# A change to a kernel

A Trainium2 kernel in raw Bass. Each change is traced through the code before it is run; then its result is given, and at the end why.

## The reference

~~~python
import numpy as np
import jax
import jax.numpy as jnp
def _softmax(x, axis=-1):
    return jax.nn.softmax(x, axis=axis)
def _gelu(x):
    return jax.nn.gelu(x, approximate=True)
def _silu(x):
    return jax.nn.silu(x)
def _sigmoid(x):
    return jax.nn.sigmoid(x)
def _layernorm(x, axis=-1, eps=1e-05):
    m = jnp.mean(x, axis=axis, keepdims=True)
    v = jnp.var(x, axis=axis, keepdims=True)
    return (x - m) / jnp.sqrt(v + eps)
def _scatter_add(tgt, idx, src, axis=0):
    return tgt.at[idx].add(src)
def _segment_sum(src, seg, n):
    return jax.ops.segment_sum(src, seg, n)
kernel_name = 'mk_flamingo_gated_d1_seqx_r8_892359'
def setup_inputs(seed: int=0):
    np.random.seed(seed)
    _w = jnp.asarray
    def _rec_inputs():
        import jax
        import jax.numpy as jnp
        _rk = jax.random.key(seed)
        x = 0.5 + 0.2887 * jax.random.normal(jax.random.fold_in(_rk, 1), (4, 256, 256), jnp.float32)
        _lenS = 256 - jax.random.randint(jax.random.fold_in(_rk, 7), (4,), 0, max(1, 256 // 4) + 1, jnp.int32)
        _lenS2 = 256 - jax.random.randint(jax.random.fold_in(_rk, 8), (4,), 0, max(1, 256 // 4) + 1, jnp.int32)
        _ctx_512P = jax.random.normal(jax.random.fold_in(_rk, 11), (4, 16, 64), jnp.float32)
        _ctx_512c = jax.random.dirichlet(jax.random.fold_in(_rk, 511), 0.3 * jnp.ones((16,), jnp.float32), (4, 256))
        _ctx_512t = jnp.einsum('bsk,bkd->bsd', _ctx_512c, _ctx_512P)
        _ctx_512t = _ctx_512t * jax.lax.rsqrt(jnp.mean(jnp.square(_ctx_512t)) + 1e-12) * 0.953939
        ctx_512 = 7.22013e-05 + 1.00017 * (_ctx_512t + 0.3 * jax.random.normal(jax.random.fold_in(_rk, 611), (4, 256, 64), jnp.float32))
        _g = jax.random.normal(jax.random.fold_in(_rk, 9001), (2, 1), jnp.float32)
        _g = jnp.sign(_g) * jnp.maximum(jnp.abs(_g), 1.0) + (_g == 0) * 1.0
        g_xattn = _g[0]
        g_ffn = _g[1]
        return (x, ctx_512, g_xattn, g_ffn)
    x, ctx_512, g_xattn, g_ffn = _rec_inputs()
    def _L0_xattn_setup():
        import jax, jax.numpy as jnp
        import numpy as np
        P_ASEM = 0.6
        key = jax.random.key(seed)
        k1, k2, k3 = jax.random.split(key, 3)
        B, N, D = (8, 256, 64)
        x = jax.random.normal(k1, (B, N, D), dtype=jnp.float32)
        adj = jax.random.uniform(k2, (B, N, N), dtype=jnp.float32)
        bound = 1.0 / np.sqrt(2 * D)
        W = jax.random.uniform(k3, (1, 2 * D), dtype=jnp.float32, minval=-bound, maxval=bound)
        b = jnp.zeros((1,), dtype=jnp.float32)
        return {'x': x, 'adj': adj, 'W': W, 'b': b}
    _L0_xattn_all = _L0_xattn_setup()
    _L0_xattn_in = {k: v for k, v in _L0_xattn_all.items() if k in ('W', 'b')}
    del _L0_xattn_all
    def _L0_ffn_setup():
        import jax, jax.numpy as jnp
        import numpy as np
        H = 256
        M = 176
        E = 32
        TOPK = 6
        G = 8
        TOPK_G = 4
        SH = 2
        B, S = (1, 128)
        key = jax.random.key(seed)
        ks = jax.random.split(key, 9)
        sc = 0.02
        return {'x': jax.random.normal(ks[0], (B, S, H), dtype=jnp.float32), 'w_router': jax.random.normal(ks[1], (H, E), dtype=jnp.float32) * sc, 'corr_bias': jax.random.normal(ks[2], (E,), dtype=jnp.float32) * 0.1, 'gate_w': jax.random.normal(ks[3], (E, H, M), dtype=jnp.float32) * sc, 'up_w': jax.random.normal(ks[4], (E, H, M), dtype=jnp.float32) * sc, 'down_w': jax.random.normal(ks[5], (E, M, H), dtype=jnp.float32) * sc, 'sh_gate_w': jax.random.normal(ks[6], (H, M * SH), dtype=jnp.float32) * sc, 'sh_up_w': jax.random.normal(ks[7], (H, M * SH), dtype=jnp.float32) * sc, 'sh_down_w': jax.random.normal(ks[8], (M * SH, H), dtype=jnp.float32) * sc}
    _L0_ffn_all = _L0_ffn_setup()
    _L0_ffn_in = {k: v for k, v in _L0_ffn_all.items() if k in ('w_router', 'corr_bias', 'gate_w', 'up_w', 'down_w', 'sh_gate_w', 'sh_up_w', 'sh_down_w')}
    del _L0_ffn_all
    return {'x': x, 'ctx_512': ctx_512, 'g_xattn': g_xattn, 'g_ffn': g_ffn, 'L0_xattn_W': _L0_xattn_in['W'], 'L0_xattn_b': _L0_xattn_in['b'], 'L0_ffn_w_router': _L0_ffn_in['w_router'], 'L0_ffn_corr_bias': _L0_ffn_in['corr_bias'], 'L0_ffn_gate_w': _L0_ffn_in['gate_w'], 'L0_ffn_up_w': _L0_ffn_in['up_w'], 'L0_ffn_down_w': _L0_ffn_in['down_w'], 'L0_ffn_sh_gate_w': _L0_ffn_in['sh_gate_w'], 'L0_ffn_sh_up_w': _L0_ffn_in['sh_up_w'], 'L0_ffn_sh_down_w': _L0_ffn_in['sh_down_w']}
def reference(x, ctx_512, g_xattn, g_ffn, L0_xattn_W, L0_xattn_b, L0_ffn_w_router, L0_ffn_corr_bias, L0_ffn_gate_w, L0_ffn_up_w, L0_ffn_down_w, L0_ffn_sh_gate_w, L0_ffn_sh_up_w, L0_ffn_sh_down_w):
    import jax
    import jax.numpy as jnp
    def _L0_xattn_ref(x, adj, W, b):
        import jax, jax.numpy as jnp
        import numpy as np
        P_ASEM = 0.6
        D = x.shape[-1]
        Wi = W[:, :D]
        Wj = W[:, D:]
        si = jnp.einsum('bnd,d->bn', x, Wi[0])
        sj = jnp.einsum('bnd,d->bn', x, Wj[0])
        xij = jax.nn.sigmoid(si[:, :, None] + sj[:, None, :] + b[0])
        return P_ASEM * xij + (1.0 - P_ASEM) * adj
    def _L0_ffn_ref(x, w_router, corr_bias, gate_w, up_w, down_w, sh_gate_w, sh_up_w, sh_down_w):
        import jax, jax.numpy as jnp
        import numpy as np
        H = 256
        M = 176
        E = 32
        TOPK = 6
        G = 8
        TOPK_G = 4
        SH = 2
        B, S = (1, 128)
        b, s, h = x.shape
        xf = x.reshape(-1, h)
        T = xf.shape[0]
        logits = xf @ w_router
        scores = jax.nn.sigmoid(logits)
        sfc = scores + corr_bias
        grp = sfc.reshape(T, G, E // G)
        top2, _ = jax.lax.top_k(grp, 2)
        group_scores = top2.sum(-1)
        _, gidx = jax.lax.top_k(group_scores, TOPK_G)
        group_mask = jax.nn.one_hot(gidx, G, dtype=jnp.float32).sum(axis=1) > 0
        score_mask = jnp.repeat(group_mask, E // G, axis=1)
        masked = jnp.where(score_mask, sfc, -jnp.inf)
        _, topk_idx = jax.lax.top_k(masked, TOPK)
        topk_w = jnp.take_along_axis(scores, topk_idx, axis=1)
        combine = jnp.zeros((T, E), dtype=x.dtype).at[jnp.arange(T)[:, None], topk_idx].add(topk_w)
        g = jnp.einsum('th,ehm->etm', xf, gate_w)
        u = jnp.einsum('th,ehm->etm', xf, up_w)
        eo = jnp.einsum('etm,emh->eth', jax.nn.silu(g) * u, down_w)
        routed = jnp.einsum('te,eth->th', combine, eo)
        shared = jax.nn.silu(xf @ sh_gate_w) * (xf @ sh_up_w) @ sh_down_w
        return (routed + shared).reshape(b, s, h)
    x = x + jnp.tanh(g_xattn[0]) * _L0_xattn_ref(ctx_512, _layernorm(x, axis=-1), L0_xattn_W, L0_xattn_b)
    x = x + jnp.tanh(g_ffn[0]) * _L0_ffn_ref(_layernorm(x, axis=-1), L0_ffn_w_router, L0_ffn_corr_bias, L0_ffn_gate_w, L0_ffn_up_w, L0_ffn_down_w, L0_ffn_sh_gate_w, L0_ffn_sh_up_w, L0_ffn_sh_down_w)
    return x
_drawn_inputs = setup_inputs
def setup_inputs(seed=0):
    import zlib
    import numpy as np
    out = dict(_drawn_inputs(seed))
    spreads = {}
    factors = {'L0_ffn_w_router': 4.16,
     'L0_ffn_corr_bias': 3.511,
     'L0_ffn_gate_w': 2.938,
     'L0_ffn_up_w': 2.907,
     'L0_ffn_down_w': 2.915,
     'L0_ffn_sh_gate_w': 2.894,
     'L0_ffn_sh_up_w': 2.829,
     'L0_ffn_sh_down_w': 2.845}
    for name, (base, spread) in spreads.items():
        noise = np.random.default_rng([zlib.crc32(name.encode()), seed]).standard_normal(out[name].shape)
        drawn = base * np.exp(spread * noise) if base else spread * noise
        out[name] = jnp.asarray(drawn.astype(out[name].dtype))
    for name, factor in factors.items():
        out[name] = (out[name] * factor).astype(out[name].dtype)
    return out
~~~

## The kernel

This version passes the check below. Parts that the changes do not touch are left out, as marked.

~~~python
from contextlib import ExitStack
import concourse.bass as bass
from concourse import mybir
F32 = mybir.dt.float32
BF16 = mybir.dt.bfloat16
I32 = mybir.dt.int32
ALU = mybir.AluOpType
ACT = mybir.ActivationFunctionType
P = 128
P_ASEM = 0.6
EPS = 1e-5
TOPK = 6
GROUPS = 8
TOPK_GROUPS = 4
RING = 4
ABSENT = -3.0e38
CHOSEN = 3.0e38
BARRED = -1.0e30
def gated_xattn_moe(nc, x, ctx, g_xattn, g_ffn, w_adj, b_adj, w_router, corr_bias, gate_w, up_w, down_w,
                    sh_gate_w, sh_up_w, sh_down_w, out):
    B, N, H = x.shape
    D = ctx.shape[2]
    E, _, M = gate_w.shape
    T = B * N
    J = T // P
    HALVES = N // P
    K = H // P
    M2 = M - P
    SH = sh_gate_w.shape[1] // M
    PER = E // GROUPS
    PAIRS = T * TOPK
    TILES = (PAIRS - E) // P + E
    FULL, REST = TILES // RING, TILES % RING
    ROW = H + E + 1
    REGION = T + P
    IDLE = E * REGION
    GROUP = J // B
    PLACED = [range(0, GROUP), range(GROUP, 2 * GROUP), range(2 * GROUP, J)]
    SUMS = 2
    FIRST = E * 5 // 8
    LATE = 1 + (E - FIRST) // RING
    PAD_TURN = 7
    ACT_PADS = 12
    TABLE_TURN = 6
    UNITS = J * SH
    with ExitStack() as stack:
        def sb(name, shape, dt=F32):
            return stack.enter_context(nc.sbuf_tensor(name, shape, dt))
        def bank(name):
            return stack.enter_context(nc.psum_tensor(name, [P, 512], F32))
        def sem(name):
            return stack.enter_context(nc.semaphore(name))
        rows_dram = nc.dram_tensor("rows_dram", [IDLE + P, ROW], F32, kind="Internal").ap()
        sums_dram = [nc.dram_tensor(f"sum{i}_dram", [T + P, H], F32, kind="Internal").ap() for i in range(SUMS)]
        wgu = sb("wgu", [P, E, K, 2 * M])
        wd0 = sb("wd0", [P, E, H])
        wd1 = sb("wd1", [M2, E, H])
        sgu = sb("sgu", [P, SH, K, 2 * M])
        sd0 = sb("sd0", [P, SH, H])
        sd1 = sb("sd1", [M2, SH, H])
        xs = sb("xs", [P, J, H])
        rows = sb("rows", [P, J, ROW])
        xn = rows[:, :, 0:H]
        comb = rows[:, :, H:H + E]
        xnT = sb("xnT", [P, K, T])
        ctxT = xnT[0:D, 0, :]
        ident = sb("ident", [P, P])
        before = sb("before", [P, P], BF16)
        ones = sb("ones", [P, P], BF16)
        pad_rows = sb("pad_rows", [P, ROW])
# ... lines 71 to 78 left out
        tg = sb("tg", [P, 2])
# ... lines 80 to 82 left out
        stats = sb("stats", [P, J, 6])
        mv = sb("mv", [P, J, 2])
        rstd = sb("rstd", [P, J])
        rstd2 = sb("rstd2", [P, J])
        power = sb("power", [P, J])
        xa = sb("xa", [P, J])
        xc = sb("xc", [P, J])
        sib = sb("sib", [P, J])
        scores = sb("scores", [P, J, E])
        gkey = sb("gkey", [P, J, GROUPS + 8 - TOPK_GROUPS])
        gmark = sb("gmark", [P, J, GROUPS + 8 - TOPK_GROUPS])
        best = sb("best", [P, J, 8])
        key = sb("key", [P, J, E + 8 - TOPK])
        mark = sb("mark", [P, J, E + 8 - TOPK])
        chosen = sb("chosen", [P, J, E])
        chosen_b = sb("chosen_b", [P, J, E], BF16)
        cnt_i = sb("cnt_i", [P, 2, E], I32)
        ntile = sb("ntile", [P, E])
        tend = sb("tend", [P, E])
        tbase = sb("tbase", [P, E])
        zero_e = sb("zero_e", [P, E])
        row_i = sb("row_i", [P, J, 8], I32)
        past = sb("past", [P, E])
        cur = sb("cur", [P, E])
        tile_of = sb("tile_of", [P, 2])
        used = sb("used", [P, 1])
        tiles = sb("tiles", [2, P], I32)
        LEAST = -(-(E - REST) // RING) - 1
        round_ends = sb("round_ends", [1, FULL - 2])
        round_ends_i = sb("round_ends_i", [1, FULL - 2], I32)
        round_is = sb("round_is", [1, FULL - 2])
        last_f = sb("last_f", [1, 1])
        last_i = sb("last_i", [1, 1], I32)
        pad_at = sb("pad_at", [1, E], I32)
        idx = sb("idx", [P, RING], I32)
        wt = sb("wt", [P, RING])
        sg = sb("sg", [P, 2, M])
        h = sb("h", [P, 2, M])
        hT = sb("hT", [P, 2, 2, P])
        work = sb("work", [P, 4, H])
        rows_flat = rows[:, :, :].rearrange("p j c -> p (j c)")
        xg = rows_flat[:, 0:RING * ROW].rearrange("p (s c) -> p s c", s=RING)
        xT = rows_flat[:, RING * ROW:RING * ROW + 2 * H].rearrange("p (s k t) -> p s k t", s=2, k=K)
        sums = [w.rearrange("p (j c) -> p j c", c=H) for w in
                (rows_flat[:, 0:J * H], xnT[:, :, :].rearrange("p k t -> p (k t)"))]
        LAST_SUM = (TILES - 1) % SUMS
        ends = [(1 - LAST_SUM, sums[0]), (LAST_SUM, sums[1])]
        ctx_sb = work[:, 0:2, :].rearrange("p a (b d) -> p (a b) d", d=D)
        sig = work[:, 0:4, :]
        y = xnT[:, :, :].rearrange("p k t -> p (k t)")[:, 0:RING * H].rearrange("p (s c) -> p s c", s=RING)
        sfc = comb
        scoresT = hT[0:E, :, :, :].rearrange("p a k t -> p (a k t)")[:, 0:GROUP * P]
        pair = chosen[:, :, :].rearrange("p j e -> p (j e)").rearrange("p (a b) -> p a b", a=4)
        pX = [bank(f"pX{i}") for i in range(2)]
        pG = [bank(f"pG{i}") for i in range(2)]
        pH = [bank(f"pH{i}") for i in range(2)]
        pY = [bank(f"pY{i}") for i in range(2)]
        sj_banks = [pG[0], pG[1], pY[0], pY[1]]
        xn_banks = [pX[0], pX[1], pG[0], pG[1]]
        si_bank, logit_bank, score_bank = pH[0], pH[0], pH[1]
        pos_banks = [pY[0], pY[1], pX[1]]
        count_bank, table_bank = pX[0], pX[1]
        s_xin = [sem(f"s_xin{b}") for b in range(B)]
        s_ctx, s_wadj, s_gates, s_cb, s_wr = (sem(n) for n in ("s_ctx", "s_wadj", "s_gates", "s_cb", "s_wr"))
        s_shw, s_expw = sem("s_shw"), [sem("s_expw0"), sem("s_expw1")]
        s_const, s_clear = sem("s_const"), sem("s_clear")
        s_dve = sem("s_dve")
        s_pool = sem("s_pool")
        s_table = sem("s_table")
        s_tanh, s_ctxT, s_ctxTc, s_wide, s_sj, s_sib = (sem(n) for n in
            ("s_tanh", "s_ctxT", "s_ctxTc", "s_wide", "s_sj", "s_sib"))
        s_var, s_rstd, s_sig, s_x1 = sem("s_var"), sem("s_rstd"), sem("s_sig"), sem("s_x1")
        s_xn, s_xnT, s_xnTc, s_logit, s_scoreT, s_scored, s_score = (sem(n) for n in
            ("s_xn", "s_xnT", "s_xnTc", "s_logit", "s_scoreT", "s_scored", "s_score"))
        s_chosen, s_pos, s_count, s_slot, s_tile_of, s_tableT, s_tiles, s_pad_at = (sem(n) for n in
            ("s_chosen", "s_pos", "s_count", "s_slot", "s_tile_of", "s_tableT", "s_tiles", "s_pad_at"))
        s_pads, s_scat = sem("s_pads"), sem("s_scat")
        s_gu, s_silu, s_h, s_hT, s_hTc, s_y, s_yc = (sem(n) for n in
            ("s_gu", "s_silu", "s_h", "s_hT", "s_hTc", "s_y", "s_yc"))
        s_xT, s_xTc, s_taken = sem("s_xT"), sem("s_xTc"), sem("s_taken")
        s_go, s_passed = sem("s_go"), sem("s_passed")
        s_load = [sem(f"s_load{i}") for i in range(RING)]
        s_add = [sem(f"s_add{i}") for i in range(RING)]
        s_sums = [[sem(f"s_sum{i}_{b}") for b in range(B)] for i in range(SUMS)]
        s_fin, s_out = sem("s_fin"), sem("s_out")
        x_rows = x.rearrange("b (h p) c -> p (b h) c", p=P)
        out_rows = out.rearrange("b (h p) c -> p (b h) c", p=P)
        block = stack.enter_context(nc.Block())
        def load_last(eng):
            return eng.value_load(last_i[0:1, 0:1], min_val=LEAST - 1, max_val=FULL - 2) + 1
        def load_expert_weights(eng, n):
            e = n // 4 * 4
            if n % 4 < 2:
                w, cols = ((gate_w, slice(0, M)), (up_w, slice(M, 2 * M)))[n % 4]
                ins = eng.dma_start(wgu[:, e:e + 4, :, cols].rearrange("p e k m -> p (e k) m"),
                                    w[e:e + 4].rearrange("e (k p) m -> p (e k) m", p=P))
            elif n % 4 == 2:
                ins = eng.dma_start(wd0[:, e:e + 4, :], down_w[e:e + 4, 0:P, :].rearrange("e p c -> p e c"))
            else:
                ins = eng.dma_start(wd1[:, e:e + 4, :], down_w[e:e + 4, P:M, :].rearrange("e p c -> p e c"))
            ins.then_inc(s_expw[0 if e < FIRST else 1], 16)
        @block.sync
        def _(sp):
            sp.dma_start(ctx_sb, ctx.rearrange("b (h p) d -> p (b h) d", p=P)).then_inc(s_ctx, 16)
            for b in range(B):
                sp.dma_start(xs[:, b * HALVES:(b + 1) * HALVES, :],
                             x_rows[:, b * HALVES:(b + 1) * HALVES, :]).then_inc(s_xin[b], 16)
            sp.dma_start(gates[:, 0:1], g_xattn.partition_broadcast(P)).then_inc(s_gates, 16)
            sp.dma_start(gates[:, 1:2], g_ffn.partition_broadcast(P)).then_inc(s_gates, 16)
# ... lines 192 to 200 left out
            for n in range(FIRST):
                load_expert_weights(sp, n)
            sp.wait_ge(s_const, 4)
            sp.dma_start(rows_dram[IDLE:IDLE + P, :], pad_rows[:, :]).then_inc(s_pads, 16)
            sp.wait_ge(s_pad_at, 1)
            with sp.Fori(0, (E - ACT_PADS) // 4) as q:
                for i in range(4):
                    at = sp.value_load(pad_at[0:1, bass.ds(q * 4 + i, 1)], min_val=0, max_val=IDLE - P)
                    sp.dma_start(rows_dram[bass.ds(at, P), :], pad_rows[:, :]).then_inc(s_pads, 16)
            sp.wait_ge(s_tiles, 1)
            last = load_last(sp)
            def row_of(t):
                return sp.value_load(tiles[1:2, bass.ds(t, 1)], min_val=0, max_val=IDLE)
            first_row = row_of(0)
            sp.wait_ge(s_pads, 16 * (E + 1))
            sp.wait_ge(s_scat, 16 * J * TOPK)
            def load(t, s, at=None):
                at = row_of(t) if at is None else at
                sp.dma_start(xg[:, s, :], rows_dram[bass.ds(at, P), :]).then_inc(s_load[s], 16)
            def reload(i, s):
                t = i * RING + s
                sp.wait_ge(s_xT, t - (RING - 1))
                sp.wait_ge(s_taken, t - (RING - 1))
                load(t, s)
            load(0, 0, first_row)
# ... lines 226 to 228 left out
                for s in range(RING):
                    reload(i, s)
                    load_expert_weights(sp, FIRST + (i - 1) * RING + s)
            with sp.Fori(LATE, FULL) as i:
                with sp.If(i < last + 1):
                    for s in range(RING):
                        reload(i, s)
            for s in range(REST):
                reload(last + 1, s)
            sp.wait_ge(s_taken, last * RING + (RING + REST))
            sp.sem_inc(s_passed, 1)
            sp.wait_ge(s_xTc, last * RING + (RING + REST))
            sp.sem_inc(s_passed, 1)
            for i, into in ends:
                for s in range(i, RING, SUMS):
                    sp.wait_ge(s_add[s], (last + (2 if s < REST else 1)) * 16)
                    sp.sem_inc(s_passed, 1)
                for b in range(B):
                    js = slice(b * HALVES, (b + 1) * HALVES)
                    sp.dma_start(into[:, js, :],
                                 sums_dram[i][0:T, :].rearrange("(j p) c -> p j c", p=P)[:, js, :]).then_inc(s_sums[i][b], 16)
            for b in range(B):
                sp.wait_ge(s_fin, b + 1)
                sp.dma_start(out_rows[:, b * HALVES:(b + 1) * HALVES, :],
                             xs[:, b * HALVES:(b + 1) * HALVES, :]).then_inc(s_out, 16)
            sp.wait_ge(s_out, 16 * B)
        @block.gpsimd
        def _(pool):
            made = [0]
            def chain(ins):
                made[0] += 1
                ins.then_inc(s_pool, 1)
                pool.wait_ge(s_pool, made[0])
            chain(pool.memset(ident[:, :], 0.0))
            pool.affine_select(out=ident[:, :], in_=ident[:, :], compare_op=ALU.not_equal, fill=1.0,
                               base=0, pattern=[[-1, P]], channel_multiplier=1).then_inc(s_const, 1)
            pool.memset(power[:, :], -0.5)
            pool.memset(ones[:, :], 1.0).then_inc(s_const, 1)
            chain(pool.memset(before[:, :], 0.0))
            chain(pool.affine_select(out=before[:, :], in_=before[:, :], compare_op=ALU.is_ge, fill=1.0,
                                     base=0, pattern=[[-1, P]], channel_multiplier=1))
            pool.iota(part_i[:, :], pattern=[[0, 1]], base=0, channel_multiplier=1)
            chain(pool.iota(region_i[:, :], pattern=[[REGION, E]], base=1, channel_multiplier=0))
            chain(pool.iota(round_ends_i[:, :], pattern=[[RING, FULL - 2]], base=2 * RING + REST, channel_multiplier=0))
            pool.tensor_copy(round_ends[:, :], round_ends_i[:, :])
            pool.tensor_copy(region[:, :], region_i[:, :])
            pool.tensor_copy(part_f[:, :], part_i[:, :])
            pool.iota(rows[:, :, H + E:ROW].bitcast(I32).rearrange("p j o -> p (j o)"), pattern=[[P, J]], base=0,
                      channel_multiplier=1).then_inc(s_const, 1)
            chain(pool.memset(pad_rows[:, :], 0.0))
            chain(pool.iota(pad_rows[:, H + E:ROW].bitcast(I32), pattern=[[0, 1]], base=T, channel_multiplier=1))
            pool.sem_inc(s_const, 1)
            pool.wait_ge(s_var, 1)
            pool.tensor_tensor(out=rstd[:, :], in0=rstd[:, :], in1=power[:, :], op=ALU.pow).then_inc(s_rstd, 1)
            def second_rstd(b):
                g = slice(b * GROUP, (b + 1) * GROUP)
                pool.wait_ge(s_var, b + 2)
                pool.tensor_tensor(out=rstd2[:, g], in0=rstd2[:, g], in1=power[:, g], op=ALU.pow).then_inc(s_rstd, 1)
            for b in range(2):
                second_rstd(b)
            for i in range(SUMS):
                pool.dma_start(sums_dram[i].rearrange("(j p) c -> p j c", p=P),
                               pad_rows[:, 0:H].unsqueeze(1).to_broadcast([P, J + 1, H])).then_inc(s_clear, 16)
            for j in range(J):
                pool.wait_ge(s_slot, 1 + [j in js for js in PLACED].index(True))
                for k in range(TOPK):
                    pool.indirect_dma_start(rows_dram[:, :], bass.IndirectOffsetOnAxis(ap=row_i[:, j, k:k + 1], axis=0),
                                            rows[:, j, :], None).then_inc(s_scat, 16)
                    if j == 0 and k in (0, 2):
                        second_rstd(2 + k // 2)
            pool.wait_ge(s_tiles, 1)
            pool.wait_ge(s_clear, 16 * SUMS)
            def turn(i, s, first=False):
                t = i * RING + s
                if not first or s >= SUMS:
                    pool.wait_ge(s_add[(s - SUMS) % RING], 16 * i + (16 if s >= SUMS else 0))
                pool.wait_ge(s_yc, t + (J + 1))
                pool.sem_inc(s_go, 1)
                pool.indirect_dma_start(sums_dram[s % SUMS][:, :], bass.IndirectOffsetOnAxis(ap=idx[:, s:s + 1], axis=0),
                                        y[:, s, :], None, compute_op=ALU.add).then_inc(s_add[s], 16)
            for s in range(RING):
                turn(0, s, first=True)
            last = load_last(pool)
            with pool.Fori(1, FULL) as i:
                with pool.If(i < last + 1):
                    for s in range(RING):
                        turn(i, s)
            for s in range(REST):
                turn(last + 1, s)
        @block.scalar
        def _(act):
            for c in range(2):
                act.dma_start(wij[:, c:c + 1], w_adj[:, c * D:(c + 1) * D].rearrange("o d -> d o")).then_inc(s_wadj, 16)
            act.wait_ge(s_wadj, 32)
            nc.scalar.activation(tg[0:D, :], wij[:, :], ACT.Sigmoid).then_inc(s_table, 1)
            act.wait_ge(s_table, 1)
            for c in range(2):
                act.wait_ge(s_ctxT, c + 1)
                nc.scalar.activation(ctxT[:, c * 512:(c + 1) * 512], pX[c][0:D, :], ACT.Copy).then_inc(s_ctxTc, 1)
            act.wait_ge(s_gates, 48)
            nc.scalar.activation(tg[:, :], gates[:, :], ACT.Tanh).then_inc(s_tanh, 1)
            act.wait_ge(s_sib, 1)
            def sigmoid(j):
                nc.scalar.activation(xs[:, j, :], xs[:, j, :], ACT.Identity, scale=xa[:, j:j + 1],
                                     bias=xc[:, j:j + 1]).then_inc(s_sig, 1)
                if j % HALVES == 0:
                    act.wait_ge(s_sj, j // HALVES + 2)
                if j >= 4:
                    act.wait_ge(s_x1, j - 3)
                nc.scalar.activation(sig[:, j % 4, :], sj_banks[j // HALVES][:, 0:N], ACT.Sigmoid,
                                     bias=sib[:, j:j + 1]).then_inc(s_sig, 1)
            def copy_xnT(b):
                for j in range(b * GROUP, (b + 1) * GROUP):
                    act.wait_ge(s_xnT, j + 1)
                    nc.scalar.activation(xnT[:, :, j * P:(j + 1) * P],
                                         xn_banks[j % 4][:, 0:K * P].rearrange("p (k t) -> p k t", k=K),
                                         ACT.Copy).then_inc(s_xnTc, 1)
            def score(b):
                act.wait_ge(s_logit, b + 1)
                nc.scalar.activation(scoresT[:, :], logit_bank[0:E, 0:GROUP * P], ACT.Sigmoid).then_inc(s_scoreT, 1)
            def copy_score(b):
                act.wait_ge(s_scored, b + 1)
                nc.scalar.activation(scores[:, b * GROUP:(b + 1) * GROUP, :].rearrange("p j e -> p (j e)"),
                                     score_bank[:, 0:GROUP * E], ACT.Copy).then_inc(s_score, 1)
# ... lines 353 to 368 left out
            def silu(n, par):
                act.wait_ge(s_gu, n + 1)
                nc.scalar.activation(sg[:, par, :], pG[par][:, 0:M], ACT.Silu).then_inc(s_silu, 1)
            for n in range(UNITS):
                silu(n, n % 2)
                first = E - ACT_PADS + 2 * (n - PAD_TURN)
                for e in range(first, min(first + 2, E)) if n >= PAD_TURN else ():
                    act.wait_ge(s_pad_at, 1)
                    at = act.value_load(pad_at[0:1, e:e + 1], min_val=0, max_val=IDLE - P)
                    act.dma_start(rows_dram[bass.ds(at, P), :], pad_rows[:, :]).then_inc(s_pads, 16)
            def copy_xT(t, par):
                act.wait_ge(s_xT, t + 1)
                nc.scalar.activation(xT[:, par, :, :].rearrange("p k t -> p (k t)"), pX[par][:, 0:K * P],
                                     ACT.Copy).then_inc(s_xTc, 1)
            def scale_y(t, s, reused, i):
                act.wait_ge(s_y, t + (J + 1))
                act.wait_ge(s_taken, t + 1)
                if reused:
                    act.wait_ge(s_add[s], i * 16)
                nc.scalar.activation(y[:, s, :], pY[s % 2][:, 0:H], ACT.Copy, scale=wt[:, s:s + 1]).then_inc(s_yc, 1)
            act.wait_ge(s_tiles, 1)
            copy_xT(0, 0)
            copy_xT(1, 1)
            silu(UNITS, 0)
            def turn(i, s, left=RING, before=2):
                t = i * RING + s
                if left > 2:
                    copy_xT(t + 2, s % 2)
                if left > 1:
                    silu(t + (UNITS + 1), (s + 1) % 2)
                if s:
                    scale_y(t - 1, s - 1, before > 0, i)
                elif before:
                    scale_y(t - 1, RING - 1, before > 1, i - 1)
# ... lines 403 to 464 left out
            def gate_up(n, par, left, w):
                for k in range(K):
                    ins = nc.tensor.matmul(pG[par][:, 0:2 * M], left(k), w(k), start=(k == 0), stop=(k == K - 1))
                ins.then_inc(s_gu, 1)
            def turn_h(n, par):
                pe.wait_ge(s_h, n + 1)
                nc.tensor.transpose(pH[par][:, 0:P], h[:, par, 0:P], ident[:, :])
                nc.tensor.transpose(pH[par][0:M2, P:2 * P], h[:, par, P:M], ident[:, :]).then_inc(s_hT, 1)
            def down(n, par, bank, w0, w1, start, stop):
                nc.tensor.matmul(bank[:, 0:H], hT[:, par, 0, :], w0, start=start, stop=False)
                ins = nc.tensor.matmul(bank[:, 0:H], hT[0:M2, par, 1, :], w1, start=False, stop=stop)
                if stop:
                    ins.then_inc(s_y, 1)
            def shared_gate_up(n):
                gate_up(n, n % 2, lambda k: xnT[:, k, (n // SH) * P:(n // SH + 1) * P], lambda k: sgu[:, n % SH, k, :])
            def shared_down(n):
                j, part = n // SH, n % SH
                if part == 0 and j >= 2:
                    pe.wait_ge(s_yc, j - 1)
                down(n, n % 2, pY[j % 2], sd0[:, part, :], sd1[:, part, :], part == 0, part == SH - 1)
            def shared_turn(n):
                if n + 1 < UNITS:
                    shared_gate_up(n + 1)
                turn_h(n, n % 2)
                if n:
                    shared_down(n - 1)
# ... lines 491 to 516 left out
            def transpose_x(s, rounds, par):
                pe.wait_ge(s_load[s], 16 * rounds)
                for k in range(K):
                    ins = nc.tensor.transpose(pX[par][:, k * P:(k + 1) * P], xg[:, s, k * P:(k + 1) * P], ident[:, :])
                ins.then_inc(s_xT, 1)
            def routed_gate_up(t, par, e):
                pe.wait_ge(s_xTc, t + 1)
                gate_up(None, par, lambda k: xT[:, par, k, :], lambda k: wgu[:, bass.ds(e, 1), k, :])
            pe.wait_ge(s_expw[0], 16 * FIRST)
            def look_up(t):
                return pe.value_load(tiles[0:1, bass.ds(t, 1)], min_val=0, max_val=E - 1)
# ... lines 528 to 531 left out
            def routed_down(t, par, e):
                down(t + UNITS, par, pY[par], wd0[:, bass.ds(e, 1), :], wd1[:, bass.ds(e, 1), :], True, True)
# ... lines 534 to 566 left out
        def _(dve):
            made = [0]
            V = nc.vector
            def link(ins):
                made[0] += 1
                ins.then_inc(s_dve, 1)
                dve.wait_ge(s_dve, made[0])
# ... lines 574 to 578 left out
            for j in range(J):
                if j % HALVES == 0:
                    dve.wait_ge(s_xin[j // HALVES], 16)
                ins = V.bn_stats(stats[:, j, :], xs[:, j, :])
            link(ins)
            for j in range(J):
                ins = V.bn_aggr(mv[:, j, :], stats[:, j, :])
            link(ins)
            V.tensor_scalar(rstd[:, :], mv[:, :, 1], EPS, None, ALU.add).then_inc(s_var, 1)
            dve.wait_ge(s_tanh, 1)
            V.tensor_scalar(kx[:, 0:1], tg[:, 0:1], 1.0 - P_ASEM, None, ALU.mult)
            link(V.tensor_scalar(kx[:, 1:2], tg[:, 0:1], P_ASEM, None, ALU.mult))
            dve.wait_ge(s_rstd, 1)
            link(V.tensor_scalar(xa[:, :], rstd[:, :], kx[:, 0:1], None, ALU.mult))
            link(V.scalar_tensor_tensor(xc[:, :], mv[:, :, 0], -1.0, xa[:, :], op0=ALU.mult, op1=ALU.mult))
            link(V.tensor_scalar(xa[:, :], xa[:, :], 1.0, None, ALU.add))
            dve.wait_ge(s_gates, 48)
            dve.wait_ge(s_sj, 1)
            V.tensor_scalar(sib[:, :], si_bank[:, 0:J], badj[:, 0:1], None, ALU.add).then_inc(s_sib, 1)
            def norm_group(b):
                dve.wait_ge(s_rstd, b + 2)
                for j in range(b * GROUP, (b + 1) * GROUP):
                    V.tensor_scalar(xn[:, j, :], xs[:, j, :], mv[:, j, 0:1], rstd2[:, j:j + 1],
                                    ALU.subtract, ALU.mult).then_inc(s_xn, 1)
            def mix_group(b):
                for j in range(b * GROUP, (b + 1) * GROUP):
                    dve.wait_ge(s_sig, 2 * j + 2)
                    V.scalar_tensor_tensor(xs[:, j, :], sig[:, j % 4, :], kx[:, 1:2], xs[:, j, :],
                                           op0=ALU.mult, op1=ALU.add).then_inc(s_x1, 1)
            def measure_group(b):
                js = range(b * GROUP, (b + 1) * GROUP)
                dve.wait_ge(s_x1, js.stop)
                for j in js:
                    ins = V.bn_stats(stats[:, j, :], xs[:, j, :])
                link(ins)
                for j in js:
                    ins = V.bn_aggr(mv[:, j, :], stats[:, j, :])
                link(ins)
                V.tensor_scalar(rstd2[:, js.start:js.stop], mv[:, js.start:js.stop, 1], EPS, None, ALU.add).then_inc(s_var, 1)
            mix_group(0)
            measure_group(0)
# ... lines 620 to 622 left out
            norm_group(1)
            dve.wait_ge(s_cb, 16)
            dve.wait_ge(s_const, 4)
            def choose(js, marks, keys, n, top):
                for j in js:
                    ins = V.max(best[:, j, :], keys[:, j, 0:n])
                link(ins)
                link(V.memset(best[:, js.start:js.stop, top:8], ABSENT))
                for j in js:
                    ins = V.match_replace(out=marks[:, j, :], in_to_replace=best[:, j, :], in_values=keys[:, j, :],
                                          imm_value=CHOSEN)
                link(ins)
            def choose_groups(b):
                js = PLACED[b]
                many = len(js)
                g = slice(js.start, js.stop)
                dve.wait_ge(s_score, js.stop // GROUP)
                link(V.tensor_tensor(sfc[:, g, :], scores[:, g, :],
                                     cb[:, :].unsqueeze(1).to_broadcast([P, many, E]), ALU.add))
# ... lines 642 to 654 left out
            def choose_experts(b):
                js = PLACED[b]
                g = slice(js.start, js.stop)
                link(V.tensor_scalar(gmark[:, g, 0:GROUPS], gmark[:, g, 0:GROUPS], CHOSEN, BARRED, ALU.is_lt, ALU.mult))
                for j in js:
                    ins = V.tensor_tensor(key[:, j, 0:E].rearrange("p (g e) -> p g e", e=PER),
                                          sfc[:, j, :].rearrange("p (g e) -> p g e", e=PER),
                                          gmark[:, j, 0:GROUPS].unsqueeze(2).to_broadcast([P, GROUPS, PER]), ALU.add)
                link(ins)
                choose(js, mark, key, E, TOPK)
                V.tensor_scalar(chosen_b[:, g, :], mark[:, g, 0:E], CHOSEN, None, ALU.is_equal).then_inc(s_chosen, 1)
                link(V.tensor_scalar(chosen[:, g, :], mark[:, g, 0:E], CHOSEN, None, ALU.is_equal))
                V.scalar_tensor_tensor(comb[:, g, :], scores[:, g, :], tg[:, 1:2], chosen[:, g, :],
                                       op0=ALU.mult, op1=ALU.mult)
            def choose_rows(b):
                js = PLACED[b]
                many = len(js)
                g = slice(js.start, js.stop)
                dve.wait_ge(s_pos, b + 1)
                link(V.tensor_tensor(mark[:, g, 0:E], pos_banks[b][:, 0:many * E].rearrange("p (j e) -> p j e", e=E),
                                     region[:, :].unsqueeze(1).to_broadcast([P, many, E]), ALU.add))
                link(V.tensor_tensor(mark[:, g, 0:E], mark[:, g, 0:E], chosen[:, g, :], ALU.mult))
                for j in js:
                    ins = V.max(best[:, j, :], mark[:, j, 0:E])
                link(ins)
                V.tensor_scalar(row_i[:, g, :], best[:, g, :], -1.0, None, ALU.add).then_inc(s_slot, 1)
            def gate(n, par):
                dve.wait_ge(s_silu, n + 1)
                V.tensor_tensor(h[:, par, :], sg[:, par, :], pG[par][:, M:2 * M], ALU.mult).then_inc(s_h, 1)
            def copy_hT(n, par):
                dve.wait_ge(s_hT, n + 1)
                V.tensor_copy(hT[:, par, 0, :], pH[par][:, 0:P])
                V.tensor_copy(hT[0:M2, par, 1, :], pH[par][0:M2, P:2 * P]).then_inc(s_hTc, 1)
            def shared_out(j):
                dve.wait_ge(s_y, j + 1)
                V.scalar_tensor_tensor(xs[:, j, :], pY[j % 2][:, 0:H], tg[:, 1:2], xs[:, j, :],
                                       op0=ALU.mult, op1=ALU.add).then_inc(s_yc, 1)
            def shared_turn(n):
                copy_hT(n, n % 2)
                if n + 1 < UNITS:
                    gate(n + 1, (n + 1) % 2)
                if n >= SH + 1 and (n - 1) % SH == 0:
                    shared_out((n - 1) // SH - 1)
# ... lines 698 to 715 left out
            choose_rows(2)
            dve.wait_ge(s_count, 1)
            link(V.tensor_copy(ntile[:, :], count_bank[:, 0:E]))
            V.scalar_tensor_tensor(pad_at[0:1, :], ntile[0:1, :], -1.0, region[0:1, :],
                                   op0=ALU.add, op1=ALU.add).then_inc(s_pad_at, 1)
            for n in range(3, TABLE_TURN - 2):
                shared_turn(n)
# ... lines 723 to 741 left out
            link(V.scalar_tensor_tensor(tile_of[:, 1:2], used[:, :], part_f[:, 0:1], tile_of[:, 1:2],
                                        op0=ALU.mult, op1=ALU.add))
            V.tensor_scalar(tile_of[:, 1:2], tile_of[:, 1:2], float(IDLE), None, ALU.add).then_inc(s_tile_of, 1)
            for n in range(TABLE_TURN - 1, TABLE_TURN + 1):
                shared_turn(n)
            dve.wait_ge(s_tableT, 1)
            V.tensor_copy(tiles[:, :], table_bank[0:2, 0:P]).then_inc(s_tiles, 1)
            dve.wait_ge(s_tiles, 1)
            for n in range(TABLE_TURN + 1, UNITS):
                shared_turn(n)
            shared_out(J - 1)
            def take(t, s, rounds, used=True):
                e = dve.value_load(tiles[0:1, bass.ds(t, 1)], min_val=0, max_val=E - 1)
                dve.wait_ge(s_load[s], 16 * rounds)
                V.tensor_copy(wt[:, s:s + 1], xg[:, s, bass.ds(e + H, 1)])
                if used:
                    dve.wait_ge(s_add[s], 16 * rounds - 16)
                V.tensor_copy(idx[:, s:s + 1], xg[:, s, H + E:ROW].bitcast(I32)).then_inc(s_taken, 1)
            take(0, 0, 1, used=False)
            gate(UNITS, 0)
            def turn(i, s, left=RING, first=False):
                t = i * RING + s
                copy_hT(t + UNITS, s % 2)
                if left > 1:
                    gate(t + (UNITS + 1), (s + 1) % 2)
                if left > 1:
                    take(t + 1, (s + 1) % RING, i + (s + 1) // RING + 1, used=not first or s + 1 >= RING)
            for s in range(RING):
                turn(0, s, first=True)
            last = load_last(dve)
            with dve.Fori(1, FULL - 1) as i:
                with dve.If(i < last):
                    for s in range(RING):
                        turn(i, s)
            for n in range(RING + REST):
                turn(last + n // RING, n % RING, RING + REST - n)
            for i, routed in ends:
                for b in range(B):
                    js = slice(b * HALVES, (b + 1) * HALVES)
                    dve.wait_ge(s_sums[i][b], 16)
                    ins = V.tensor_tensor(xs[:, js, :], xs[:, js, :], routed[:, js, :], ALU.add)
                    if i == LAST_SUM:
                        ins.then_inc(s_fin, 1)
                if i != LAST_SUM:
                    link(ins)
_INS = ['x', 'ctx_512', 'g_xattn', 'g_ffn', 'L0_xattn_W', 'L0_xattn_b', 'L0_ffn_w_router', 'L0_ffn_corr_bias',
        'L0_ffn_gate_w', 'L0_ffn_up_w', 'L0_ffn_down_w', 'L0_ffn_sh_gate_w', 'L0_ffn_sh_up_w', 'L0_ffn_sh_down_w']
_OUTS = [((4, 256, 256), 'float32')]
def kernel(**inputs):
    import numpy as _np
    import concourse.bacc as _bacc
    from concourse import mybir as _mybir
    from concourse.bass_utils import run_bass_kernel_spmd as _run
    nc = _bacc.Bacc("TRN2", target_bir_lowering=False, num_devices=1)
    arrays, args = {}, []
    for name in _INS:
        a = _np.ascontiguousarray(inputs[name])
        arrays[f"in_{name}_dram"] = a
        args.append(nc.dram_tensor(f"in_{name}_dram", a.shape, _mybir.dt.from_np(a.dtype), kind="ExternalInput").ap())
    for i, (shape, dtype) in enumerate(_OUTS):
        dt = _mybir.dt.from_np(_np.dtype(dtype))
        args.append(nc.dram_tensor(f"out_{i}_dram", shape, dt, kind="ExternalOutput").ap())
# ... lines 804 to 808 left out
~~~

## The check

Each version is built for the chip and then run in the instruction-level simulator with its race detector on. The run must end, and the outputs must be finite and agree with the reference within bounds. A version can fail by a data race, a semaphore race, a deadlock, NaN or inf, wrong values, a read of memory that it has not written, or a refusal by the build. The simulator fills memory that was never written with NaN and refuses most reads of bytes that still belong to an earlier tile.

## Change 1, to the kernel above

~~~diff
--- before.py
+++ after.py
@@ -31,12 +31,12 @@
     PAIRS = T * TOPK
     TILES = (PAIRS - E) // P + E
     FULL, REST = TILES // RING, TILES % RING
-    ROW = H + E + 1
+    ROW = H + 2 * E
     REGION = T + P
     IDLE = E * REGION
     GROUP = J // B
     PLACED = [range(0, GROUP), range(GROUP, 2 * GROUP), range(2 * GROUP, J)]
-    SUMS = 2
+    SPARE = T * TOPK
     FIRST = E * 5 // 8
     LATE = 1 + (E - FIRST) // RING
     PAD_TURN = 7
@@ -51,10 +51,11 @@
         def sem(name):
             return stack.enter_context(nc.semaphore(name))
         rows_dram = nc.dram_tensor("rows_dram", [IDLE + P, ROW], F32, kind="Internal").ap()
-        sums_dram = [nc.dram_tensor(f"sum{i}_dram", [T + P, H], F32, kind="Internal").ap() for i in range(SUMS)]
+        picks_dram = nc.dram_tensor("picks_dram", [SPARE + P, H], F32, kind="Internal").ap()
         wgu = sb("wgu", [P, E, K, 2 * M])
         wd0 = sb("wd0", [P, E, H])
-        wd1 = sb("wd1", [M2, E, H])
+        wd1_all = sb("wd1_all", [P, E, H])
+        wd1 = wd1_all[0:M2, :, :]
         sgu = sb("sgu", [P, SH, K, 2 * M])
         sd0 = sb("sd0", [P, SH, H])
         sd1 = sb("sd1", [M2, SH, H])
@@ -89,12 +90,15 @@
         xc = sb("xc", [P, J])
         sib = sb("sib", [P, J])
         scores = sb("scores", [P, J, E])
+        nth = scores
         gkey = sb("gkey", [P, J, GROUPS + 8 - TOPK_GROUPS])
         gmark = sb("gmark", [P, J, GROUPS + 8 - TOPK_GROUPS])
         best = sb("best", [P, J, 8])
         key = sb("key", [P, J, E + 8 - TOPK])
         mark = sb("mark", [P, J, E + 8 - TOPK])
         chosen = sb("chosen", [P, J, E])
+        pick_base = sb("pick_base", [P, J])
+        pick_base_i = sb("pick_base_i", [P, J], I32)
         chosen_b = sb("chosen_b", [P, J, E], BF16)
         cnt_i = sb("cnt_i", [P, 2, E], I32)
         ntile = sb("ntile", [P, E])
@@ -119,14 +123,12 @@
         sg = sb("sg", [P, 2, M])
         h = sb("h", [P, 2, M])
         hT = sb("hT", [P, 2, 2, P])
-        work = sb("work", [P, 4, H])
+        work = wd1_all[:, E - 4:E, :]
         rows_flat = rows[:, :, :].rearrange("p j c -> p (j c)")
         xg = rows_flat[:, 0:RING * ROW].rearrange("p (s c) -> p s c", s=RING)
         xT = rows_flat[:, RING * ROW:RING * ROW + 2 * H].rearrange("p (s k t) -> p s k t", s=2, k=K)
-        sums = [w.rearrange("p (j c) -> p j c", c=H) for w in
-                (rows_flat[:, 0:J * H], xnT[:, :, :].rearrange("p k t -> p (k t)"))]
-        LAST_SUM = (TILES - 1) % SUMS
-        ends = [(1 - LAST_SUM, sums[0]), (LAST_SUM, sums[1])]
+        picks = wgu[:, :, :, :].rearrange("p e k m -> p (e k m)")[:, 0:TOPK * J * H].rearrange(
+            "p (r j c) -> p r j c", r=TOPK, j=J)
         ctx_sb = work[:, 0:2, :].rearrange("p a (b d) -> p (a b) d", d=D)
         sig = work[:, 0:4, :]
         y = xnT[:, :, :].rearrange("p k t -> p (k t)")[:, 0:RING * H].rearrange("p (s c) -> p s c", s=RING)
@@ -145,7 +147,7 @@
         s_xin = [sem(f"s_xin{b}") for b in range(B)]
         s_ctx, s_wadj, s_gates, s_cb, s_wr = (sem(n) for n in ("s_ctx", "s_wadj", "s_gates", "s_cb", "s_wr"))
         s_shw, s_expw = sem("s_shw"), [sem("s_expw0"), sem("s_expw1")]
-        s_const, s_clear = sem("s_const"), sem("s_clear")
+        s_const = sem("s_const")
         s_dve = sem("s_dve")
         s_pool = sem("s_pool")
         s_table = sem("s_table")
@@ -163,7 +165,7 @@
         s_go, s_passed = sem("s_go"), sem("s_passed")
         s_load = [sem(f"s_load{i}") for i in range(RING)]
         s_add = [sem(f"s_add{i}") for i in range(RING)]
-        s_sums = [[sem(f"s_sum{i}_{b}") for b in range(B)] for i in range(SUMS)]
+        s_picks = [sem(f"s_pick{r}") for r in range(TOPK)]
         s_fin, s_out = sem("s_fin"), sem("s_out")
         x_rows = x.rearrange("b (h p) c -> p (b h) c", p=P)
         out_rows = out.rearrange("b (h p) c -> p (b h) c", p=P)
@@ -235,18 +237,14 @@
                         reload(i, s)
             for s in range(REST):
                 reload(last + 1, s)
-            sp.wait_ge(s_taken, last * RING + (RING + REST))
+            sp.wait_ge(s_gu, last * RING + (RING + REST + UNITS))
             sp.sem_inc(s_passed, 1)
-            sp.wait_ge(s_xTc, last * RING + (RING + REST))
-            sp.sem_inc(s_passed, 1)
-            for i, into in ends:
-                for s in range(i, RING, SUMS):
-                    sp.wait_ge(s_add[s], (last + (2 if s < REST else 1)) * 16)
-                    sp.sem_inc(s_passed, 1)
-                for b in range(B):
-                    js = slice(b * HALVES, (b + 1) * HALVES)
-                    sp.dma_start(into[:, js, :],
-                                 sums_dram[i][0:T, :].rearrange("(j p) c -> p j c", p=P)[:, js, :]).then_inc(s_sums[i][b], 16)
+            for s in range(RING):
+                sp.wait_ge(s_add[s], (last + (2 if s < REST else 1)) * 16)
+                sp.sem_inc(s_passed, 1)
+            for r in range(TOPK):
+                sp.dma_start(picks[:, r, :, :],
+                             picks_dram[r * T:(r + 1) * T, :].rearrange("(j p) c -> p j c", p=P)).then_inc(s_picks[r], 16)
             for b in range(B):
                 sp.wait_ge(s_fin, b + 1)
                 sp.dma_start(out_rows[:, b * HALVES:(b + 1) * HALVES, :],
@@ -273,10 +271,13 @@
             pool.tensor_copy(round_ends[:, :], round_ends_i[:, :])
             pool.tensor_copy(region[:, :], region_i[:, :])
             pool.tensor_copy(part_f[:, :], part_i[:, :])
-            pool.iota(rows[:, :, H + E:ROW].bitcast(I32).rearrange("p j o -> p (j o)"), pattern=[[P, J]], base=0,
-                      channel_multiplier=1).then_inc(s_const, 1)
+            for js in PLACED:
+                ins = pool.iota(pick_base_i[:, js.start:js.stop], pattern=[[P - TOPK * T, len(js)]],
+                                base=js.start * P - T, channel_multiplier=1)
+            chain(ins)
+            pool.tensor_copy(pick_base[:, :], pick_base_i[:, :]).then_inc(s_const, 1)
             chain(pool.memset(pad_rows[:, :], 0.0))
-            chain(pool.iota(pad_rows[:, H + E:ROW].bitcast(I32), pattern=[[0, 1]], base=T, channel_multiplier=1))
+            chain(pool.iota(pad_rows[:, H + E:ROW].bitcast(I32), pattern=[[0, E]], base=SPARE, channel_multiplier=1))
             pool.sem_inc(s_const, 1)
             pool.wait_ge(s_var, 1)
             pool.tensor_tensor(out=rstd[:, :], in0=rstd[:, :], in1=power[:, :], op=ALU.pow).then_inc(s_rstd, 1)
@@ -286,9 +287,6 @@
                 pool.tensor_tensor(out=rstd2[:, g], in0=rstd2[:, g], in1=power[:, g], op=ALU.pow).then_inc(s_rstd, 1)
             for b in range(2):
                 second_rstd(b)
-            for i in range(SUMS):
-                pool.dma_start(sums_dram[i].rearrange("(j p) c -> p j c", p=P),
-                               pad_rows[:, 0:H].unsqueeze(1).to_broadcast([P, J + 1, H])).then_inc(s_clear, 16)
             for j in range(J):
                 pool.wait_ge(s_slot, 1 + [j in js for js in PLACED].index(True))
                 for k in range(TOPK):
@@ -297,17 +295,14 @@
                     if j == 0 and k in (0, 2):
                         second_rstd(2 + k // 2)
             pool.wait_ge(s_tiles, 1)
-            pool.wait_ge(s_clear, 16 * SUMS)
-            def turn(i, s, first=False):
+            def turn(i, s):
                 t = i * RING + s
-                if not first or s >= SUMS:
-                    pool.wait_ge(s_add[(s - SUMS) % RING], 16 * i + (16 if s >= SUMS else 0))
                 pool.wait_ge(s_yc, t + (J + 1))
                 pool.sem_inc(s_go, 1)
-                pool.indirect_dma_start(sums_dram[s % SUMS][:, :], bass.IndirectOffsetOnAxis(ap=idx[:, s:s + 1], axis=0),
-                                        y[:, s, :], None, compute_op=ALU.add).then_inc(s_add[s], 16)
+                pool.indirect_dma_start(picks_dram[:, :], bass.IndirectOffsetOnAxis(ap=idx[:, s:s + 1], axis=0),
+                                        y[:, s, :], None).then_inc(s_add[s], 16)
             for s in range(RING):
-                turn(0, s, first=True)
+                turn(0, s)
             last = load_last(pool)
             with pool.Fori(1, FULL) as i:
                 with pool.If(i < last + 1):
@@ -664,8 +659,12 @@
                 choose(js, mark, key, E, TOPK)
                 V.tensor_scalar(chosen_b[:, g, :], mark[:, g, 0:E], CHOSEN, None, ALU.is_equal).then_inc(s_chosen, 1)
                 link(V.tensor_scalar(chosen[:, g, :], mark[:, g, 0:E], CHOSEN, None, ALU.is_equal))
-                V.scalar_tensor_tensor(comb[:, g, :], scores[:, g, :], tg[:, 1:2], chosen[:, g, :],
-                                       op0=ALU.mult, op1=ALU.mult)
+                link(V.scalar_tensor_tensor(comb[:, g, :], scores[:, g, :], tg[:, 1:2], chosen[:, g, :],
+                                            op0=ALU.mult, op1=ALU.mult))
+                link(V.tensor_tensor_scan(nth[:, g, :].rearrange("p j e -> p (j e)"), chosen[:, g, :].rearrange("p j e -> p (j e)"),
+                                          zero_e[:, 0:1].to_broadcast([P, len(js) * E]), 0.0, ALU.add, ALU.add))
+                V.scalar_tensor_tensor(rows[:, g, H + E:ROW].bitcast(I32), nth[:, g, :], float(T),
+                                       pick_base[:, g].unsqueeze(2).to_broadcast([P, len(js), E]), op0=ALU.mult, op1=ALU.add)
             def choose_rows(b):
                 js = PLACED[b]
                 many = len(js)
@@ -756,7 +755,7 @@
                 V.tensor_copy(wt[:, s:s + 1], xg[:, s, bass.ds(e + H, 1)])
                 if used:
                     dve.wait_ge(s_add[s], 16 * rounds - 16)
-                V.tensor_copy(idx[:, s:s + 1], xg[:, s, H + E:ROW].bitcast(I32)).then_inc(s_taken, 1)
+                V.tensor_copy(idx[:, s:s + 1], xg[:, s, bass.ds(e + (H + E), 1)].bitcast(I32)).then_inc(s_taken, 1)
             take(0, 0, 1, used=False)
             gate(UNITS, 0)
             def turn(i, s, left=RING, first=False):
@@ -775,15 +774,13 @@
                         turn(i, s)
             for n in range(RING + REST):
                 turn(last + n // RING, n % RING, RING + REST - n)
-            for i, routed in ends:
-                for b in range(B):
-                    js = slice(b * HALVES, (b + 1) * HALVES)
-                    dve.wait_ge(s_sums[i][b], 16)
-                    ins = V.tensor_tensor(xs[:, js, :], xs[:, js, :], routed[:, js, :], ALU.add)
-                    if i == LAST_SUM:
-                        ins.then_inc(s_fin, 1)
-                if i != LAST_SUM:
-                    link(ins)
+            for r in range(TOPK - 1):
+                dve.wait_ge(s_picks[r], 16)
+                link(V.tensor_tensor(xs[:, :, :], xs[:, :, :], picks[:, r, :, :], ALU.add))
+            dve.wait_ge(s_picks[TOPK - 1], 16)
+            for b in range(B):
+                js = slice(b * HALVES, (b + 1) * HALVES)
+                V.tensor_tensor(xs[:, js, :], xs[:, js, :], picks[:, TOPK - 1, js, :], ALU.add).then_inc(s_fin, 1)
 _INS = ['x', 'ctx_512', 'g_xattn', 'g_ffn', 'L0_xattn_W', 'L0_xattn_b', 'L0_ffn_w_router', 'L0_ffn_corr_bias',
         'L0_ffn_gate_w', 'L0_ffn_up_w', 'L0_ffn_down_w', 'L0_ffn_sh_gate_w', 'L0_ffn_sh_up_w', 'L0_ffn_sh_down_w']
 _OUTS = [((4, 256, 256), 'float32')]
~~~

### Trace

1. The hunks in order.
 - Constants: `ROW` 289 to 320; `SUMS` gone; `SPARE` = 6144.
 - DRAM: `sums_dram` is replaced by `picks_dram` [6272, 256].
 - SBUF: `wd1` becomes partitions 0:48 of `wd1_all`, and `work` becomes its experts 28..31. `nth` aliases `scores`. `pick_base` and `pick_base_i` are new. `picks` aliases `wgu`.
 - Semaphores: `s_clear` and `s_sums` go; `s_picks` [6] comes.
 - SP tail: waits on `s_gu` and `s_add`, then makes six reads of `picks_dram`.
 - Pool: iotas for `pick_base` and the pad columns; the clears go; `turn` loses its `s_add` wait and its accumulate.
 - DVE: a scan and a row-number op in `choose_experts`; the `idx` column is picked by expert; a six-part final sum.

2. Constants: T=1024, J=8, E=32, TILES = 6112//128 + 32 = 79, FULL=19, REST=3, UNITS=16. SBUF loses `work` (4096 bytes) and gains 8·31·4 = 992, plus 124, plus 64. `wd1` already reserved its bytes on all partitions. The total shrinks, so space is not at issue.

3. Are the new row numbers right? `nth` runs over the flattened group. At local tile l, the chosen expert of rank r has count 6l + r + 1. Multiplied by 1024 and added to l·(128−6144) + 128·start − 1024 + p, this gives 1024r + 128(start+l) + p.
 - First trip: j=0, r=0 gives p.
 - Middle: start=2, l=1, r=3 gives 3072+384+p.
 - Last: start=4, l=3, r=5 gives 5120+896+p, at most 6143.
 Every token's six picks fill six distinct blocks, and all integers are far below 2^24. Columns of unchosen experts may be negative, but `take` reads only `e + (H + E)`, at most 319, inside ROW=320.

4. Who writes `pick_base` before DVE reads it? The Pool iotas are chained, and the `tensor_copy` carries `.then_inc(s_const, 1)`. Increments are `ident` 1, `ones` 2, this copy 3 and the final `sem_inc` 4. DVE has `dve.wait_ge(s_const, 4)` before any choosing, which covers it. Each Q7 core reads only partitions it wrote itself. The iota step −6016 fits 16 bits.

5. Is the scan safe on `scores`? The `comb` op that reads `scores` is now linked, and so is the scan. ACT's `copy_score` for a later group writes other j. `choose_groups` waits `js.stop // GROUP`, so PLACED[2] has both of its groups before it starts. The row-number op follows a linked scan. Later links in `choose_rows` precede the `s_slot` increment, so the scatter of `rows[:, j, :]` finds all 320 columns written. The scan's second input is `zero_e[:, 0:1]`; its memset is in omitted lines, so whether it precedes this earlier read cannot be settled. No fault rests on it.

6. Does `work` inside `wd1_all` collide with weights? Experts 28..31 of `wd1` are filled only by n=31, at i=3, s=3. `reload(3, 3)` waits `s_xT` and `s_taken` at 12 just before. `s_taken` comes from DVE after all `mix_group` reads of `sig`, each of which waited for ACT's write through `s_sig`. Both `ctx_sb` and `sig` are therefore finished.

7. Does `picks` overwrite weights still in use? It needs 6·8·256 = 12288 floats per partition of 22528, up to expert 17. SP waits `s_gu >= last*4 + 7 + 16`. Shared units give 16, and the routed tiles number (last+1)*4+3, so the count is the last gate-up. With last=17 it is 91 = 16+75, and 4·18+3 = 75 agrees. Experts 0..19 loaded under `s_expw[0]`, which PE waits for at `16 * FIRST`. The down weights are elsewhere. The removed `s_taken` and `s_xTc` waits protected `rows`, which the final reads no longer write.

8. Are the picks complete when read? Slots 0..2 reach (last+2)·16 and slot 3 (last+1)·16, all awaited. Each r has its own semaphore. DVE waits for it, links the first five sums, and emits four `s_fin` increments against waits of 1..4. The spare rows 6144..6271 are never read back. `s_passed` gets 5 increments instead of 6; no printed line waits on it.

9. Which orders left with the `turn` edit? The old line was `pool.wait_ge(s_add[(s - SUMS) % RING], ...)`. It made tile t wait for tile t−2, the last user of the same table. What remains is `pool.wait_ge(s_yc, t + (J + 1))`. ACT's `scale_y` waits `s_add[s]` at i*16 before reusing `y[:, s, :]`, and DVE waits the same before `idx`. Tile t+4 is thus ordered after tile t, so `y`, `idx` and each `s_add[s]` stay sound. Tiles t and t+1 have nothing between their scatters.

10. Do scatters of t and t+1 touch the same DRAM rows? Real picks are disjoint by step 3. Pad rows carry `base=SPARE, channel_multiplier=1`, so pad row p always names 6144+p, whatever the expert. `pad_at` is the expert's count plus its region base, so the first padding row after the real rows is pad row 0. Within one tile the numbers are distinct. Across tiles they are not: each expert with a partial last tile names 6144 onward, and idle tiles at IDLE name all of 6144..6271.

11. Do such tiles stand next to one another? About 192 pairs per expert give many experts one or two tiles. With 32 experts in up to 79 slots, adjacent or near-adjacent partial tiles are expected. Trip i=0 gives an example. Scatter t=0 is issued after `s_yc` 9, t=1 after 10, t=2 after 11 and t=3 after 12, with no `s_add` wait anywhere. A pair such as t=1 and t=3, both closing an expert, both write row 6144. In a later trip tile 4i+1 is ordered only after 4i−3. In the tail with idle slots, two neighbours can both write all 128 spare rows.

12. Does the shared Pool queue order them? The Trainium skill page "DMA: Bandwidth & Descriptors" says two DMAs through the same engine are not ordered in their writes, and only the completion semaphore orders them. The write-write overlap on `picks_dram` is therefore unordered. The bytes are never read and are near zero, so the outputs cannot be wrong by it.

13. Would the detector see it? The passing kernel issues 48 unordered indirect scatters into `rows_dram[:, :]`, so whole-tensor treatment is excluded. Those rows are disjoint in fact, so they fit a detector that resolves addresses equally well as one that leaves indirect rows out. The printed code does not separate the two.

14. Weighing. Row arithmetic, aliases, counts and final sums close. The one genuine defect is the unordered writes of spare rows 6144.. by nearby tiles. It is met during the routed rounds, before any output. No deadlock or wrong number precedes it. The forecast is a data race, with a substantial chance that a harmless, index-dependent overlap goes unreported.

Verdict before the run: it fails with a data race (chance of passing: 46 in 100).

### Result

The version produced NaN or inf.

~~~text
NonfiniteError: rows has 194 nan elements, 0.47363281249999994%
~~~

## Trying a fix

The message counts 194 NaN elements in `rows`; at 0.4736% that is out of 40960 = 128·320, the size of one `rows[:, j, :]`. It gives no line. Step 3 passed the negative columns as unread by `take`, but the scatter reads all 320 columns as F32. Before a token's first chosen expert, `nth` is 6l, so `float(T)` and `pick_base` give 128(start+l) − 1024 + p, between −1024 and −1. As int32 these bits start 0xFFFFF, and read as F32 they are NaN. The set-off is `base=js.start * P - T`. One cure is to make every column nonnegative. Counting blocks downwards does that without a further instruction: unchosen leading columns become 6144 + 128(start+l) + p. The pad columns, 6144 to 6271, are already positive.

~~~diff
--- before.py
+++ after.py
@@ -273,6 +273,6 @@
             pool.tensor_copy(part_f[:, :], part_i[:, :])
             for js in PLACED:
-                ins = pool.iota(pick_base_i[:, js.start:js.stop], pattern=[[P - TOPK * T, len(js)]],
-                                base=js.start * P - T, channel_multiplier=1)
+                ins = pool.iota(pick_base_i[:, js.start:js.stop], pattern=[[P + TOPK * T, len(js)]],
+                                base=js.start * P + TOPK * T, channel_multiplier=1)
             chain(ins)
             pool.tensor_copy(pick_base[:, :], pick_base_i[:, :]).then_inc(s_const, 1)
@@ -664,5 +664,5 @@
                 link(V.tensor_tensor_scan(nth[:, g, :].rearrange("p j e -> p (j e)"), chosen[:, g, :].rearrange("p j e -> p (j e)"),
                                           zero_e[:, 0:1].to_broadcast([P, len(js) * E]), 0.0, ALU.add, ALU.add))
-                V.scalar_tensor_tensor(rows[:, g, H + E:ROW].bitcast(I32), nth[:, g, :], float(T),
+                V.scalar_tensor_tensor(rows[:, g, H + E:ROW].bitcast(I32), nth[:, g, :], float(-T),
                                        pick_base[:, g].unsqueeze(2).to_broadcast([P, len(js), E]), op0=ALU.mult, op1=ALU.add)
             def choose_rows(b):
~~~

Rank r of tile j now names 1024(5 − r) + 128j + p: six distinct blocks, 0 to 6143, all written once and summed in another order. Leading columns reach at most 7167 and are never used as indices. The step 6272 fits 16 bits, and the products are exact in fp32. No wait, count or size changes. The remaining risk is the overlap of spare rows 6144 onward between unordered scatters, which the first failure came too early to test. Chance of passing: 62 in 100.

The patched version failed with a data race.

~~~text
RaceCondition: Single-core race (core 0)
WRITE(picks_dram) without proper synchronization with prior op WRITE(picks_dram) that updates s_add2 to 48, but this WRITE only waited on s_add2 >= 32. Both are SDMA packets (numbered per (queue, engine) ring, over the whole run, in the order their producers registered them): prior is packet #58 on SWDGE queue 0 (qPoolDynamic) engine 0; current is packet #59 on SWDGE queue 0 (qPoolDynamic) engine 0: same ring (engine 0), but no packet from #58 up to (not including) #59 carries DMB or WB, and a bit on the later packet itself orders nothing before it. Remedy: DMB or WB on the earlier packet (or  [cut]
[cut]
~~~

### A second try, on top of the first

The first fault is gone: no NaN is reported, and the overlap left open in step 14 now shows. The message, cut at its end, has one write to `picks_dram` raise `s_add2` to 48, which is tile 10 (i=2, s=2). The later write, next on the ring and so likely tile 11, has waited only for 32, tile 6. Both fit pad rows 6144 onward, from `base=SPARE`. Change 1 set this off by dropping the `s_add` wait from `turn`; `s_yc` counts ACT's products, not landed scatters. A repair must order every pair of tiles, since all share one table; the old distance of two would leave neighbours open. Spare rows per expert would still let idle tiles collide. So each scatter waits for the one before: 16·i+16 on slot s−1, or 16·i on slot 3.

~~~diff
--- before.py
+++ after.py
@@ -296,6 +296,8 @@
                         second_rstd(2 + k // 2)
             pool.wait_ge(s_tiles, 1)
-            def turn(i, s):
+            def turn(i, s, first=False):
                 t = i * RING + s
+                if not first or s:
+                    pool.wait_ge(s_add[(s - 1) % RING], 16 * i + (16 if s else 0))
                 pool.wait_ge(s_yc, t + (J + 1))
                 pool.sem_inc(s_go, 1)
@@ -303,5 +305,5 @@
                                         y[:, s, :], None).then_inc(s_add[s], 16)
             for s in range(RING):
-                turn(0, s)
+                turn(0, s, first=True)
             last = load_last(pool)
             with pool.Fori(1, FULL) as i:
~~~

Tile 11 now waits for `s_add2` at 48, and by induction every scatter follows all earlier ones, idle tiles included. Each awaited increment belongs to a scatter Pool has already issued, so no deadlock arises, and the slot's next increment is issued after the wait. In the tail, slot 3 stands at 16·(last+1), as asked. Untested still are the reads into `picks` over `wgu` and the final sums, whose waits close by steps 7 and 8. Chance of passing: 80 in 100.

The patched version passed the check.

The first patch was run alone: no NaN was reported, and the race came instead. The second was run only on top of it, and the patched version was not run on a chip. Three statements of the last try go too far. That dropping the `s_add` wait set off the race is only half of it: the old wait never ordered neighbours such as tiles 10 and 11, which can meet because one table now stands in place of two. "A repair must order every pair of tiles" is false: separate spare rows for each `idx` slot would also do, since tile t+4 already follows tile t. That "idle tiles collide" rests on left-out lines. Scatters with disjoint rows now wait too, which gives up their overlap. The spare rows are never read back, so the new waits answer the race report and change no output.

## Why change 1 failed

The first rule, finiteness of a scatter's source read as F32, comes from the message. Before the change the iota gave 0 to 1023 and the pad column 1024 to 1151, all zero or tiny positive floats. On a chip the scatter has one dtype on both sides and only moves bytes. `take` reads only its own expert's column as int32 and the transposes take columns 0:H, so the negated step satisfies the checker.

The second rule is that a write is not ordered after an earlier write, even in one ring, so two Pool scatters that name one row need a completion wait or an explicit Pool drain between them. Before the change, scatters into one table kept that wait, and neighbouring tiles wrote different tables.

The trace in hindsight. Step 3 found the negative values and dismissed them because "`take` reads only `e + (H + E)`". It assumed that reader was the only one. Step 5 even named the other, the scatter of `rows[:, j, :]` with all 320 columns, and asked only whether they were written.

Step 14 wrongly forecast the race as the first failure: the scatters into `rows_dram`, which read the NaN bits, run before any routed tile. Its forecast of the race itself held, and the second run met it where steps 9 to 12 had placed it. Step 13 left open whether the detector follows indirect rows; a report on `picks_dram`, with none on the disjoint scatters into `rows_dram`, fits one that resolves addresses.

To carry over. When a change stores computed integers in a float32 tensor through a bitcast, work out their sign and bit pattern over every column that any float-typed DMA reads, unused columns included.
